# A change to a kernel

A Trainium2 kernel in Tile for eight cores. Each change is traced through the code before it is run; then its result is given, and at the end why.

## The inputs

From the reference program:

~~~python
kernel_name = 'mk_metaformer_d1_conv_nhwc768_r4_41262d'
~~~

The reference program's inputs, by name, type and shape, before any split over the cores:

~~~text
x: bfloat16 [4, 32, 32, 192]
L0_conv_Wq: bfloat16 [192, 192]
L0_conv_bq: bfloat16 [192]
L0_conv_Wk: bfloat16 [192, 192]
L0_conv_bk: bfloat16 [192]
L0_conv_Wv: bfloat16 [192, 192]
L0_conv_bv: bfloat16 [192]
L0_conv_Wp: bfloat16 [192, 192]
L0_conv_bp: bfloat16 [192]
L0_conv_rel_h: bfloat16 [63, 16]
L0_conv_rel_w: bfloat16 [63, 16]
L0_ffn_w1: bfloat16 [768, 192]
L0_ffn_b1: bfloat16 [768]
L0_ffn_alpha_w1: bfloat16 [768]
L0_ffn_alpha_a1: bfloat16 [192]
L0_ffn_w2: bfloat16 [192, 768]
L0_ffn_b2: bfloat16 [192]
L0_ffn_alpha_w2: bfloat16 [192]
L0_ffn_alpha_a2: bfloat16 [768]
~~~

## The kernel

This version passes the check below. Lines that stand in the diff are not repeated here, as marked.

~~~python
import concourse.bass as bass
from concourse import mybir
F32 = mybir.dt.float32
BF = mybir.dt.bfloat16
I8 = mybir.dt.int8
I32 = mybir.dt.int32
# ... lines 7 to 16 stand in the diff
    from contextlib import ExitStack
# ... lines 18 to 362 stand in the diff
~~~

## The check

Each version is built for the chip and then run in the instruction-level simulator with its race detector on. The run must end, and the outputs must be finite and agree with the reference within bounds. A version can fail by a data race, a semaphore race, a deadlock, NaN or inf, wrong values, a read of memory that it has not written, or a refusal by the build. The simulator fills memory that was never written with NaN and refuses most reads of bytes that still belong to an earlier tile. Tile gives a tile its slot at its first write; tiles of one tag take their slots in the order in which the code first writes them, while other ready work may be reordered; a deadlock over slots is found when the kernel is built.

## Change 1, to the kernel above

~~~diff
--- before.py
+++ after.py
@@ -7,10 +7,9 @@
 ACT = mybir.ActivationFunctionType
 OP = mybir.AluOpType
 AX = mybir.AxisListType
+ET = mybir.EngineType
 def input_shard_spec():
     return {"x": (("core_a", "core_b"), None, None, None)}
-def win(ap, dims):
-    return bass.AP(ap.tensor, ap.offset, [list(ap.ap[0])] + [list(d) for d in dims])
 def kernel(tc, ins, outs):
     nc = tc.nc
     pe, dve, act, pool = nc.tensor, nc.vector, nc.scalar, nc.gpsimd
@@ -18,345 +17,413 @@
     with ExitStack() as es:
         sb = es.enter_context(tc.tile_pool(name="sb", bufs=1))
         wk = es.enter_context(tc.tile_pool(name="wk", bufs=2))
-        pp = es.enter_context(tc.tile_pool(name="pp", bufs=6))
+        pp = es.enter_context(tc.tile_pool(name="pp", bufs=8))
         psS = es.enter_context(tc.tile_pool(name="psS", bufs=2, space=bass.MemoryType.PSUM))
         psM = es.enter_context(tc.tile_pool(name="psM", bufs=2, space=bass.MemoryType.PSUM))
-        def S_tile():
-            return psS.tile([128, 3, 512], F32, name="S", tag="S")
-        def M_tile(shape, dt):
-            return psM.tile(shape, dt, name="M", tag="M")
+        psO = es.enter_context(tc.tile_pool(name="psO", bufs=2, space=bass.MemoryType.PSUM))
+        def S_tile(shape=(128, 3, 512), dt=F32):
+            return psS.tile(list(shape), dt, name="S", tag="S")
+        def M_tile(shape=(128, 256), dt=F32):
+            return psM.tile(list(shape), dt, name="M", tag="M")
         xin = ins["x"].rearrange("b h w c -> (b h w) c")
         x = sb.tile([128, 8, 192], BF, name="x")
         xv = xin.rearrange("(p j) c -> p j c", j=8)
         nc.sync.dma_start(out=x[:, 0:4, :], in_=xv[:, 0:4, :])
         nc.scalar.dma_start(out=x[:, 4:8, :], in_=xv[:, 4:8, :])
-        def wload(name, eng):
-            t = sb.tile([96, 2, 192], BF, name=name)
-            eng.dma_start(out=t[:], in_=ins["L0_conv_" + name].rearrange("(k p) n -> p k n", p=96))
+        act.preload_act_table_set("natural_log_exp_and_others")
+        def cload(name, shape, src, eng=nc.sync):
+            t = sb.tile(shape, BF, name=name)
+            eng.dma_start(out=t[:], in_=src)
             return t
-        wq_s = wload("Wq", nc.sync)
-        wk_s = wload("Wk", nc.scalar)
-        spid = nc.sync.partition_id()
-        shalf = spid % 2
-        relw_s = sb.tile([63, 16], BF, name="relw_s")
-        nc.scalar.dma_start(out=relw_s[:], in_=ins["L0_conv_rel_w"][:, :])
-        relh_s = sb.tile([47, 16], BF, name="relh_s")
-        nc.sync.dma_start(out=relh_s[:], in_=ins["L0_conv_rel_h"][bass.ds(shalf * 16, 47), :])
+        wq_s = cload("wq_s", [96, 2, 192], ins["L0_conv_Wq"].rearrange("(k p) n -> p k n", p=96))
+        rel_s = sb.tile([63, 2, 16], BF, name="rel_s")
+        nc.sync.dma_start(out=rel_s[:, 0, :], in_=ins["L0_conv_rel_w"][:, :])
+        nc.sync.dma_start(out=rel_s[:, 1, :], in_=ins["L0_conv_rel_h"][:, :])
+        wk_s = cload("wk_s", [96, 2, 192], ins["L0_conv_Wk"].rearrange("(k p) n -> p k n", p=96))
         ppid = nc.tensor.partition_id()
         phalf = pe.snap((ppid % 2) * 512)
-        wv = sb.tile([128, 2, 192], BF, name="wv")
+        poff = pe.snap(16 - (ppid % 2) * 16)
+        warm = sb.tile([128, 512], BF, name="warm")
+        dve.memset(warm[:].bitcast(I32), 0)
         wqp = sb.tile([128, 2, 12, 32], BF, name="wqp")
         wkp = sb.tile([128, 2, 12, 32], BF, name="wkp")
+        wv = sb.tile([128, 2, 192], BF, name="wv")
         dve.memset(wqp[:].bitcast(I32), 0)
-        dve.memset(wkp[:].bitcast(I32), 0)
-        dve.memset(wv[96:128, 1, :], 0.0)
+        nc.sync.dma_start(out=wqp[96:97, 1, :, 0:16], in_=ins["L0_conv_bq"].rearrange("(o h c) -> o h c", o=1, c=16))
         nc.sync.dma_start(out=wv[0:96], in_=ins["L0_conv_Wv"].rearrange("(k p) n -> p k n", p=96))
-        nc.sync.dma_start(out=wv[112:113, 1, :], in_=ins["L0_conv_bv"][None, :])
-        nc.scalar.dma_start(out=wqp[112:113, 1, :, 0:16], in_=ins["L0_conv_bq"].rearrange("(o h c) -> o h c", o=1, c=16))
-        def bload(name, n, eng):
-            t = sb.tile([128, n], BF, name=name)
-            eng.dma_start(out=t[:], in_=ins[name][None, :].to_broadcast([128, n]))
-            return t
+        nc.sync.dma_start(out=wv[96:97, 1, :], in_=ins["L0_conv_bv"][None, :])
         io = sb.tile([128, 128], I32, name="io")
         pool.iota(io[:], [[1, 128]], base=128, channel_multiplier=-1)
+        ioj = sb.tile([63, 63], I32, name="ioj")
+        pool.iota(ioj[:], [[1, 63]], base=0, channel_multiplier=1)
+        rhw = sb.tile([63, 2, 4, 128], BF, name="rhw")
+        pool.memset(rhw[:].bitcast(I32), 0)
+        xnT = sb.tile([128, 2, 1024], BF, name="xnT")
         ident = sb.tile([128, 128], BF, name="ident")
         dve.tensor_single_scalar(ident[:], io[:], 128.0, OP.is_equal)
+        j62 = sb.tile([63, 63], BF, name="j62")
+        dve.tensor_single_scalar(j62[:], ioj[:], 62.0, OP.is_equal)
         io2 = sb.tile([128, 128], I32, name="io2")
         dve.tensor_single_scalar(io2[:], io[:], 31, OP.bitwise_and)
         i32t = sb.tile([128, 128], BF, name="i32t")
         dve.tensor_single_scalar(i32t[:], io2[:], 0.0, OP.is_equal)
-        ioj = sb.tile([63, 63], I32, name="ioj")
-        pool.iota(ioj[:], [[1, 63]], base=0, channel_multiplier=1)
-        j62 = sb.tile([63, 63], BF, name="j62")
-        dve.tensor_single_scalar(j62[:], ioj[:], 62.0, OP.is_equal)
-        xnT = sb.tile([128, 2, 1024], BF, name="xnT")
-        pool.memset(xnT[96:128, 1, :], 1.0)
-        cx = xnT[96:128, 1, :]
-        pool.affine_select(out=cx, in_=cx, pattern=[[0, 2], [1, 16], [0, 32]], base=0, channel_multiplier=-1,
-                           compare_op=OP.is_equal, fill=0.0)
-        pool.affine_select(out=cx, in_=cx, pattern=[[0, 1024]], base=-16, channel_multiplier=1,
-                           compare_op=OP.not_equal, fill=1.0)
         eps6 = sb.tile([128, 1], F32, name="eps6")
         dve.memset(eps6[:], 1e-6)
         eps5 = sb.tile([128, 1], F32, name="eps5")
         dve.memset(eps5[:], 1e-5)
-        rw = sb.tile([63, 4, 128], BF, name="rw")
-        rh = sb.tile([47, 4, 128], BF, name="rh")
-        pool.memset(rw[:].bitcast(I32), 0)
-        pool.memset(rh[:].bitcast(I32), 0)
-        for h in range(4):
-            pool.tensor_copy(rw[:, h, 32 * h:32 * h + 16], relw_s[:])
-            pool.tensor_copy(rh[:, h, 32 * h:32 * h + 16], relh_s[:])
-        tp = M_tile([128, 8, 64], F32)
-        for h in range(4):
-            pe.matmul(tp[:, h, 0:63], lhsT=rw[:, h, :], rhs=j62[:], start=True, stop=True)
-            pe.matmul(tp[:, 4 + h, 0:47], lhsT=rh[:, h, :], rhs=j62[0:47, 16:63], start=True, stop=True)
-        tr = sb.tile([128, 8, 64], BF, name="tr")
-        act.copy(tr[:, 4:8, 0:47], tp[:, 4:8, 0:47])
-        act.copy(tr[:, 0:4, 0:63], tp[:, 0:4, 0:63])
-        tha = sb.tile([128, 4, 16, 32], BF, name="tha")
-        thb = sb.tile([128, 4, 16, 32], BF, name="thb")
-        idv = ident[:].rearrange("p (h c) -> p h c", c=32)[:, :, 0:16].unsqueeze(2).to_broadcast([128, 4, 16, 16])
-        for h in range(4):
-            idh = ident[:, 32 * h:32 * h + 16].unsqueeze(1).to_broadcast([128, 16, 16])
-            pool.tensor_copy(tha[:, h, :, 0:16], idh)
-            pool.tensor_copy(thb[:, h, :, 0:16], idh)
-            base = tr[:, 4 + h, 0:1]
-            pool.tensor_copy(tha[:, h, :, 16:32], win(base, [[1, 16], [1, 16]]))
-            base = tr[:, 4 + h, 16:17]
-            pool.tensor_copy(thb[:, h, :, 16:32], win(base, [[1, 16], [1, 16]]))
-        pool.tensor_copy(wqp[0:96, :, :, 0:16], wq_s[:].rearrange("p k (h c) -> p k h c", c=16))
-        act.mul(wkp[0:96, :, :, 0:16], wk_s[:].rearrange("p k (h c) -> p k h c", c=16), 0.25)
-        pool.tensor_copy(wkp[96:128, 1, :, 16:32], i32t[96:128, 0:16].unsqueeze(1).to_broadcast([32, 12, 16]))
-        def stats(src, nblk, eps, extra=None):
-            st = sb.tile([128, nblk, 6], F32, name=f"st{nblk}")
-            for j in range(nblk):
-                dve.bn_stats(st[:, j, :], src[:, j, :])
-            mv = sb.tile([128, nblk, 6], F32, name=f"mv{nblk}")
-            s1, dm, m2, var, rs, nb = (mv[:, :, i] for i in range(6))
-            dve.tensor_tensor(s1, st[:, :, 1], st[:, :, 4], OP.add)
-            dve.tensor_tensor(dm, st[:, :, 1], st[:, :, 4], OP.subtract)
-            dve.tensor_tensor(m2, st[:, :, 2], st[:, :, 5], OP.add)
-            dve.tensor_tensor(dm, dm, dm, OP.mult)
-            dve.tensor_scalar(dm, dm, 48.0, None, OP.mult)
-            dve.tensor_tensor(m2, m2, dm, OP.add)
-            act.activation(var, m2, ACT.Ln, bias=eps[:], scale=1.0 / 192)
-            act.activation(rs, var, ACT.Exp, scale=-0.5)
-            if extra is not None:
-                dve.tensor_scalar(rs, rs, extra, None, OP.mult)
-            dve.scalar_tensor_tensor(nb, s1, -0.5, rs, OP.mult, OP.mult)
-            return rs, nb
-        rs, nb = stats(x, 8, eps6)
-        xn = sb.tile([128, 8, 192], BF, name="xn")
-        xnTv = xnT[0:96].rearrange("c k (p j) -> c k j p", j=8)
-        for q in range(2):
-            tp = M_tile([96, 4, 2, 128], BF)
-            for jj in range(4):
-                j = q * 4 + jj
-                dve.tensor_scalar(xn[:, j, :], x[:, j, :], rs[:, j:j + 1], nb[:, j:j + 1], OP.mult, OP.add)
-                for k in range(2):
-                    pe.transpose(tp[:, jj, k, :], xn[:, j, 96 * k:96 * k + 96], ident[:])
-            for k in range(2):
-                (act.copy if k else dve.tensor_copy)(xnTv[:, k, q * 4:q * 4 + 4, :], tp[:, :, k, :])
-        KA = (96, 113)
-        qg = sb.tile([128, 3, 512], BF, name="qg")
-        qps = S_tile()
-        for g in range(3):
-            for k in range(2):
-                pe.matmul(qps[:, g, :], lhsT=wqp[0:KA[k], k, 4 * g:4 * g + 4, :],
-                          rhs=xnT[0:KA[k], k, bass.ds(phalf, 512)], start=k == 0, stop=k == 1)
-        dve.tensor_copy(qg[:, 0:1], qps[:, 0:1])
-        act.copy(qg[:, 1:3], qps[:, 1:3])
-        kg = sb.tile([128, 3, 1024], BF, name="kg")
-        vp = sb.tile([128, 8, 12, 32], BF, name="vp")
-        pool.memset(vp[:, :, :, 16:32], 1.0)
-        def k_proj(g):
-            kps = S_tile()
-            for n in range(2):
-                for k in range(2):
-                    pe.matmul(kps[:, n, :], lhsT=wkp[0:KA[k], k, 4 * g:4 * g + 4, :],
-                              rhs=xnT[0:KA[k], k, 512 * n:512 * n + 512], start=k == 0, stop=k == 1)
-            dve.tensor_copy(kg[:, g, 0:512], kps[:, 0, :])
-            (act.copy if g == 0 else dve.tensor_copy)(kg[:, g, 512:1024], kps[:, 1, :])
-        k_proj(0)
-        qa = sb.tile([128, 3, 512], BF, name="qa")
-        qb = sb.tile([128, 3, 512], BF, name="qb")
-        qw = sb.tile([128, 3, 512], BF, name="qw")
-        qgv = qg[:].rearrange("p g (a w) -> p g a w", w=32)
-        def rel_h(th, dst):
-            ps = S_tile()
-            psv = ps[:].rearrange("p g (a w) -> p g a w", w=32)
-            for a in range(16):
-                for g in range(3):
-                    for h in range(4):
-                        pe.matmul(psv[32 * h:32 * h + 32, g, a, :], lhsT=th[:, h, 15 - a, :], rhs=qgv[:, g, a, :],
-                                  start=True, stop=True)
-            dve.tensor_copy(dst[:, 0:1], ps[:, 0:1])
-            act.copy(dst[:, 1:3], ps[:, 1:3])
-        def rel_w(dst):
-            ps = S_tile()
-            psv = ps[:].rearrange("p g (a w) -> p g a w", w=32)
-            for w in range(32):
-                for g in range(3):
-                    for h in range(4):
-                        pe.matmul(psv[32 * h:32 * h + 32, g, :, w], lhsT=tr[:, h, 31 - w:63 - w], rhs=qgv[:, g, :, w],
-                                  start=True, stop=True)
-            dve.tensor_copy(dst[:, 0:1], ps[:, 0:1])
-            act.copy(dst[:, 1:3], ps[:, 1:3])
-        rel_h(tha, qa)
-        rel_w(qw)
-        rel_h(thb, qb)
-        k_proj(1)
-        k_proj(2)
-        for b2 in range(4):
-            vps = M_tile([128, 2, 192], F32)
-            for i in range(2):
-                b = b2 * 2 + i
-                for k in range(2):
-                    pe.matmul(vps[:, i, :], lhsT=xnT[0:KA[k], k, 128 * b:128 * b + 128], rhs=wv[0:KA[k], k, :],
-                              start=k == 0, stop=k == 1)
-            dve.tensor_copy(vp[:, 2 * b2:2 * b2 + 2, :, 0:16], vps[:].rearrange("p b (h c) -> p b h c", c=16))
-        seq = [(g, b, h) for g in range(3) for b in range(8) for h in range(4)]
-        tiles = [seq[3 * i:3 * i + 3] for i in range(32)]
-        on = sb.tile([128, 3, 512], BF, name="on")
-        O = {}
-        P = {}
-        def scores(t):
-            s = S_tile()
-            for i, (g, b, h) in enumerate(tiles[t]):
-                q = qa if b < 4 else qb
-                r = slice(32 * h, 32 * h + 32)
-                pe.matmul(s[:, i, :], lhsT=kg[r, g, 128 * b:128 * b + 128], rhs=q[r, g, :], start=True, stop=False)
-            for i, (g, b, h) in enumerate(tiles[t]):
-                r = slice(32 * h, 32 * h + 32)
-                pe.matmul(s[:, i, :], lhsT=i32t[r, :], rhs=qw[r, g, :], start=False, stop=True)
-            p = pp.tile([128, 3, 512], BF, name="P", tag="P")
-            act.activation(p[:], s[:], ACT.Exp)
-            P[t] = p
-        def av(t):
-            for i, (g, b, h) in enumerate(tiles[t]):
-                if g not in O:
-                    O[g] = M_tile([128, 512], F32)
-                pe.matmul(O[g][32 * h:32 * h + 32, :], lhsT=vp[:, b, 4 * g + h, :], rhs=P[t][:, i, :],
-                          start=b == 0, stop=b == 7)
-                if b == 7 and h == 3:
-                    normalise(g)
-        def normalise(g):
-            l = wk.tile([128, 512], F32, name="l")
-            dve.stream_shuffle(l[:], O[g][:], [16] * 32)
-            r = wk.tile([128, 512], F32, name="r")
-            if g < 2:
-                dve.reciprocal(r[:], l[:])
-            else:
-                act.activation(r[:], l[:], ACT.Ln)
-                act.activation(r[:], r[:], ACT.Exp, scale=-1.0)
-            dve.tensor_tensor(on[:, g, :], O[g][:], r[:], OP.mult)
-        LAG = 2
-        for t in range(32 + LAG):
-            if t < 32:
-                scores(t)
-            if t >= LAG:
-                av(t - LAG)
-        xo = sb.tile([128, 4, 192], BF, name="xo")
-        nc.sync.dma_start(out=xo[:], in_=xin[bass.ds(shalf * 512, 512), :].rearrange("(p j) c -> p j c", j=4))
+        dve.memset(wkp[:].bitcast(I32), 0)
+        pool.memset(xnT[96:97, 1, :].bitcast(I32), 0x3F803F80)
+        spid = nc.sync.partition_id()
+        shalf = spid % 2
+        xo = sb.tile([128, 2, 2, 192], BF, name="xo")
+        nc.sync.dma_start(out=xo[:], in_=xin[bass.ds(shalf * 512, 512), :].rearrange("(c p j) n -> p c j n", c=2, j=2))
+        w1 = cload("w1", [128, 6, 192], ins["L0_ffn_w1"].rearrange("(p k) c -> p k c", k=6))
+        w2 = cload("w2", [96, 2, 768], ins["L0_ffn_w2"].rearrange("(p k) n -> p k n", k=2))
+        aw1 = cload("aw1", [128, 6], ins["L0_ffn_alpha_w1"].rearrange("(p k) -> p k", k=6))
+        b1 = cload("b1", [128, 6], ins["L0_ffn_b1"].rearrange("(p k) -> p k", k=6))
+        aw2 = cload("aw2", [96, 2], ins["L0_ffn_alpha_w2"].rearrange("(p k) -> p k", k=2))
+        def bload(name, n):
+            return cload(name, [128, n], ins[name][None, :].to_broadcast([128, n]))
         wp = sb.tile([128, 3, 192], BF, name="wp")
         pool.memset(wp[:].bitcast(I32), 0)
         for h in range(4):
             nc.sync.dma_start(out=wp[32 * h:32 * h + 16, :, :],
                               in_=ins["L0_conv_Wp"].rearrange("(g h c) n -> h c g n", h=4, c=16)[h])
-        bp = bload("L0_conv_bp", 192, nc.sync)
-        b2 = bload("L0_ffn_b2", 192, nc.sync)
-        aw2b = bload("L0_ffn_alpha_w2", 192, nc.sync)
-        aa1 = bload("L0_ffn_alpha_a1", 192, nc.sync)
-        aa2 = bload("L0_ffn_alpha_a2", 768, nc.sync)
-        w1 = sb.tile([128, 6, 192], BF, name="w1")
-        nc.sync.dma_start(out=w1[:], in_=ins["L0_ffn_w1"].rearrange("(p k) c -> p k c", k=6))
-        w2 = sb.tile([96, 2, 768], BF, name="w2")
-        nc.sync.dma_start(out=w2[:], in_=ins["L0_ffn_w2"].rearrange("(p k) n -> p k n", k=2))
-        aw1 = sb.tile([128, 6], BF, name="aw1")
-        nc.sync.dma_start(out=aw1[:], in_=ins["L0_ffn_alpha_w1"].rearrange("(p k) -> p k", k=6))
-        b1 = sb.tile([128, 6], BF, name="b1")
-        nc.sync.dma_start(out=b1[:], in_=ins["L0_ffn_b1"].rearrange("(p k) -> p k", k=6))
-        aw2 = sb.tile([96, 2], BF, name="aw2")
-        nc.sync.dma_start(out=aw2[:], in_=ins["L0_ffn_alpha_w2"].rearrange("(p k) -> p k", k=2))
-        a1 = sb.tile([128, 4], F32, name="a1")
-        dve.tensor_reduce(a1[:, 0:1], aa1[:], AX.X, OP.add)
-        dve.tensor_reduce(a1[:, 1:2], aa2[:], AX.X, OP.add)
-        dve.tensor_scalar(a1[:, 0:1], a1[:, 0:1], 1.0 / 192, None, OP.mult)
-        dve.tensor_scalar(a1[:, 1:2], a1[:, 1:2], 1.0 / 768, None, OP.mult)
-        dve.reciprocal(a1[:, 2:4], a1[:, 0:2])
-        a1m, a2m, ia1, ia2 = (a1[:, i:i + 1] for i in range(4))
-        s1 = sb.tile([128, 6], F32, name="s1")
-        dve.tensor_scalar(s1[:], aw1[:], a1m, None, OP.mult)
-        b1f = sb.tile([128, 6], F32, name="b1f")
-        dve.tensor_copy(b1f[:], b1[:])
-        gam = sb.tile([128, 192], F32, name="gam")
-        dve.tensor_scalar(gam[:], aw2b[:], a2m, None, OP.mult)
-        iaw1 = sb.tile([128, 6], F32, name="iaw1")
-        dve.reciprocal(iaw1[:], aw1[:])
-        iaw2 = sb.tile([96, 2], F32, name="iaw2")
-        dve.reciprocal(iaw2[:], aw2[:])
+        bp = bload("L0_conv_bp", 192)
+        b2 = bload("L0_ffn_b2", 192)
+        aw2b = bload("L0_ffn_alpha_w2", 192)
+        aa1 = bload("L0_ffn_alpha_a1", 192)
+        aa2 = bload("L0_ffn_alpha_a2", 768)
+        es.enter_context(tc.manual_schedule(engines={ET.PE, ET.Activation}))
+        wps = S_tile()
+        def warmup(n, w=512):
+            for i in range(n):
+                pe.matmul(wps[:, 0, 0:w], lhsT=warm[:, 0:128], rhs=warm[:, 0:w], start=True, stop=True)
+        warmup(12)
+        for h in range(4):
+            pool.tensor_copy(rhw[:, :, h, 32 * h:32 * h + 16], rel_s[:])
+        tp = M_tile([128, 4, 64])
+        for h in range(4):
+            pe.matmul(tp[:, h, 0:63], lhsT=rhw[:, 0, h, :], rhs=j62[:], start=True, stop=True)
+        trw = sb.tile([128, 4, 64], BF, name="trw")
+        act.copy(trw[:, :, 0:63], tp[:, :, 0:63])
+        tp = M_tile([128, 4, 48])
+        for h in range(4):
+            pe.matmul(tp[:, h, 0:47], lhsT=rhw[:, 1, h, :], rhs=j62[:, bass.ds(poff, 47)], start=True, stop=True)
+        trh = sb.tile([128, 4, 48], BF, name="trh")
+        act.copy(trh[:, :, 0:47], tp[:, :, 0:47])
+        pool.tensor_copy(wqp[0:96, :, :, 0:16], wq_s[:].rearrange("p k (h c) -> p k h c", c=16))
+        pool.tensor_scalar(wkp[0:96, :, :, 0:16], wk_s[:].rearrange("p k (h c) -> p k h c", c=16), 0.25, None, OP.mult)
+        def stats(src, n, eps, name, extra=None):
+            st = sb.tile([128, n, 6], F32, name="st" + name)
+            mv = sb.tile([128, n, 2], F32, name="mv" + name)
+            rn = sb.tile([128, 3, n], F32, name="rn" + name)
+            for j in range(n):
+                dve.bn_stats(st[:, j, :], src(j))
+            for j in range(n):
+                dve.bn_aggr(mv[:, j, :], st[:, j:j + 1, :])
+            lg, rs, nb = rn[:, 0], rn[:, 1], rn[:, 2]
+            act.activation(lg, mv[:, :, 1], ACT.Ln, bias=eps[:])
+            act.activation(rs, lg, ACT.Exp, scale=-0.5)
+            if extra is not None:
+                dve.tensor_scalar(rs, rs, extra, None, OP.mult)
+            dve.scalar_tensor_tensor(nb, mv[:, :, 0], -1.0, rs, OP.mult, OP.mult)
+            return rs, nb
+        xn = sb.tile([128, 8, 192], BF, name="xn")
+        xnTv = xnT[0:96].rearrange("c k (p j) -> c k j p", j=8)
+        for q in range(2):
+            rs, nb = stats(lambda j: x[:, 4 * q + j, :], 4, eps6, f"a{q}")
+            tp = S_tile([96, 2, 4, 128], BF)
+            for jj in range(4):
+                j = q * 4 + jj
+                if jj % 2:
+                    act.activation(xn[:, j, :], x[:, j, :], ACT.Identity, bias=nb[:, jj:jj + 1], scale=rs[:, jj:jj + 1])
+                else:
+                    dve.tensor_scalar(xn[:, j, :], x[:, j, :], rs[:, jj:jj + 1], nb[:, jj:jj + 1], OP.mult, OP.add)
+                for k in range(2):
+                    pe.transpose(tp[:, k, jj, :], xn[:, j, 96 * k:96 * k + 96], ident[:])
+            act.copy(xnTv[:, 0, q * 4:q * 4 + 4, :], tp[:, 0])
+            dve.tensor_copy(xnTv[:, 1, q * 4:q * 4 + 4, :], tp[:, 1])
+        KA = (96, 97)
+        qg = sb.tile([128, 3, 512], BF, name="qg")
+        kg = sb.tile([128, 3, 1024], BF, name="kg")
+        vp = sb.tile([128, 8, 12, 32], BF, name="vp")
+        qh = sb.tile([128, 3, 512], BF, name="qh")
+        qw = sb.tile([128, 3, 512], BF, name="qw")
+        pool.memset(vp[:, :, :, 16:32], 1.0)
+        qga = qg[:].rearrange("p g (a w) -> p g a w", w=32)
+        qha = qh[:].rearrange("p g (a w) -> p g a w", w=32)
+        qwa = qw[:].rearrange("p g (a w) -> p g w a", w=32)
+        def mm_q(ps, g, o, n):
+            for k in range(2):
+                pe.matmul(ps, lhsT=wqp[0:KA[k], k, 4 * g:4 * g + 4, :],
+                          rhs=xnT[0:KA[k], k, bass.ds(phalf + o, n)], start=k == 0, stop=k == 1)
+        def mm_k(ps, g, o, n):
+            for k in range(2):
+                pe.matmul(ps, lhsT=wkp[0:96, k, 4 * g:4 * g + 4, :], rhs=xnT[0:96, k, o:o + n],
+                          start=k == 0, stop=k == 1)
+        def mm_h(ps, g, a0, n):
+            for a in range(n):
+                pe.matmul(ps[:, a, :], lhsT=trh[:, :, 15 - a0 - a:47 - a0 - a], rhs=qga[:, g, a0 + a, :],
+                          start=True, stop=True)
+        def mm_w(ps, g, w0, n):
+            for w in range(n):
+                pe.matmul(ps[:, w, :], lhsT=trw[:, :, 31 - w0 - w:63 - w0 - w], rhs=qga[:, g, :, w0 + w],
+                          start=True, stop=True)
+        s0 = S_tile()
+        mm_q(s0[:, 0, :], 0, 0, 512)
+        dve.tensor_copy(qg[:, 0], s0[:, 0])
+        s1 = S_tile()
+        mm_k(s1[:, 0, :], 0, 0, 512)
+        act.copy(kg[:, 0, 0:512], s1[:, 0])
+        sh = s0[:, 1].rearrange("p (a w) -> p a w", w=32)
+        sw = s0[:, 2].rearrange("p (w a) -> p w a", a=16)
+        mm_w(sw, 0, 0, 32)
+        dve.tensor_copy(qwa[:, 0], sw)
+        mm_h(sh, 0, 0, 16)
+        act.copy(qha[:, 0], sh)
+        mm_k(s1[:, 1, :], 0, 512, 512)
+        dve.tensor_copy(kg[:, 0, 512:1024], s1[:, 1])
+        def job_q(g, i):
+            m = M_tile()
+            mm_q(m[:], g, 256 * i, 256)
+            dve.tensor_copy(qg[:, g, 256 * i:256 * i + 256], m[:])
+        def job_k(g, i):
+            m = M_tile()
+            mm_k(m[:], g, 256 * i, 256)
+            dve.tensor_copy(kg[:, g, 256 * i:256 * i + 256], m[:])
+        def job_h(g, i):
+            m = M_tile([128, 8, 32])
+            mm_h(m, g, 8 * i, 8)
+            dve.tensor_copy(qha[:, g, 8 * i:8 * i + 8], m[:])
+        def job_w(g, i):
+            m = M_tile([128, 16, 16])
+            mm_w(m, g, 16 * i, 16)
+            dve.tensor_copy(qwa[:, g, 16 * i:16 * i + 16], m[:])
+        def job_v(b):
+            m = M_tile([128, 192])
+            for k in range(2):
+                pe.matmul(m[:], lhsT=xnT[0:KA[k], k, 128 * b:128 * b + 128], rhs=wv[0:KA[k], k, :],
+                          start=k == 0, stop=k == 1)
+            dve.tensor_copy(vp[:, b, :, 0:16], m[:].rearrange("p (h c) -> p h c", c=16))
+        W = {}
+        def prep_scalars():
+            a1 = sb.tile([128, 4], F32, name="a1")
+            dve.tensor_reduce(a1[:, 0:1], aa1[:], AX.X, OP.add)
+            dve.tensor_reduce(a1[:, 1:2], aa2[:], AX.X, OP.add)
+            dve.tensor_scalar(a1[:, 0:1], a1[:, 0:1], 1.0 / 192, None, OP.mult)
+            dve.tensor_scalar(a1[:, 1:2], a1[:, 1:2], 1.0 / 768, None, OP.mult)
+            dve.reciprocal(a1[:, 2:4], a1[:, 0:2])
+            a1m, a2m, W["ia1"], W["ia2"] = (a1[:, i:i + 1] for i in range(4))
+            W["s1"] = sb.tile([128, 6], F32, name="s1")
+            dve.tensor_scalar(W["s1"][:], aw1[:], a1m, None, OP.mult)
+            W["b1"] = sb.tile([128, 6], F32, name="b1f")
+            dve.tensor_copy(W["b1"][:], b1[:])
+            W["gam"] = sb.tile([128, 192], F32, name="gam")
+            dve.tensor_scalar(W["gam"][:], aw2b[:], a2m, None, OP.mult)
+            lim = sb.tile([128, 4], F32, name="lim")
+            dve.tensor_scalar(lim[:, 0:1], W["ia2"], 10.0, None, OP.mult)
+            dve.tensor_scalar(lim[:, 1:2], W["ia2"], -10.0, None, OP.mult)
+            dve.tensor_tensor(lim[:, 2:3], lim[:, 0:1], lim[:, 1:2], OP.max)
+            dve.tensor_tensor(lim[:, 3:4], lim[:, 0:1], lim[:, 1:2], OP.min)
+            dve.tensor_scalar(lim[:, 0:1], lim[:, 2:3], 7.0, None, OP.min)
+            W["hi"] = lim[:, 0:1]
+            lo8 = sb.tile([128, 1], I8, name="lo8")
+            dve.tensor_scalar(lo8[:], lim[:, 3:4], -8.0, None, OP.max)
+            dve.tensor_copy(lim[:, 1:2], lo8[:])
+            W["lo"] = lim[:, 1:2]
+            W["iaw1"] = sb.tile([128, 6], F32, name="iaw1")
+            dve.reciprocal(W["iaw1"][:], aw1[:])
+            W["iaw2"] = sb.tile([96, 2], F32, name="iaw2")
+            dve.reciprocal(W["iaw2"][:], aw2[:])
+            W["xr"] = sb.tile([128, 2, 2, 192], F32, name="xr")
+            pool.tensor_tensor(W["xr"][:], xo[:], bp[:].unsqueeze(1).unsqueeze(1).to_broadcast([128, 2, 2, 192]), OP.add)
         w18 = sb.tile([128, 6, 192], I8, name="w18")
         wq1 = sb.tile([128, 6, 192], BF, name="wq1")
         w28 = sb.tile([96, 2, 768], I8, name="w28")
         wq2 = sb.tile([96, 2, 768], BF, name="wq2")
-        for k in range(6):
-            dve.tensor_scalar(w18[:, k], w1[:, k], iaw1[:, k:k + 1], None, OP.mult)
-        for k in range(2):
-            dve.tensor_scalar(w28[:, k], w2[:, k], iaw2[:, k:k + 1], None, OP.mult)
-        dve.tensor_scalar(wq1[:], w18[:], 7.0, -8.0, OP.min, OP.max)
-        dve.tensor_scalar(wq2[:], w28[:], 7.0, -8.0, OP.min, OP.max)
         wq1T = sb.tile([96, 2, 6, 128], BF, name="wq1T")
         wq2T = sb.tile([128, 6, 192], BF, name="wq2T")
-        for c in range(2):
-            tp = M_tile([96, 6, 128], BF)
-            for k in range(6):
-                pe.transpose(tp[:, k, :], wq1[:, k, 96 * c:96 * c + 96], ident[:])
-            dve.tensor_copy(wq1T[:, c], tp[:])
         wq2v = wq2[:].rearrange("p c (h k) -> p c k h", k=6)
         wq2Tv = wq2T[:].rearrange("p k (d c) -> p c k d", c=2)
-        for c in range(2):
-            tp = M_tile([128, 6, 96], BF)
+        def prep_w1(i):
+            for k in (3 * i, 3 * i + 1, 3 * i + 2):
+                dve.tensor_scalar(w18[:, k], w1[:, k], W["iaw1"][:, k:k + 1], None, OP.mult)
+            dve.tensor_scalar(wq1[:, 3 * i:3 * i + 3], w18[:, 3 * i:3 * i + 3], 7.0, -8.0, OP.min, OP.max)
+        def prep_w2(c):
+            dve.tensor_scalar(w28[:, c], w2[:, c], W["iaw2"][:, c:c + 1], None, OP.mult)
+            dve.tensor_scalar(wq2[:, c], w28[:, c], 7.0, -8.0, OP.min, OP.max)
+        def job_w1t(c, i):
+            m = M_tile([96, 3, 128], BF)
+            for kk in range(3):
+                pe.transpose(m[:, kk, :], wq1[:, 3 * i + kk, 96 * c:96 * c + 96], ident[:])
+            dve.tensor_copy(wq1T[:, c, 3 * i:3 * i + 3], m[:])
+        def job_w2t(c, i):
+            m = M_tile([128, 3, 96], BF)
+            for kk in range(3):
+                pe.transpose(m[:, kk, :], wq2v[:, c, 3 * i + kk, :], ident[0:96, 0:96])
+            dve.tensor_copy(wq2Tv[:, c, 3 * i:3 * i + 3], m[:])
+        on = sb.tile([128, 3, 512], BF, name="on")
+        onv = on[:].rearrange("p g (c t j) -> p g c j t", c=2, j=2)
+        t_ = sb.tile([128, 2, 2, 192], F32, name="t_")
+        tb = sb.tile([128, 2, 2, 192], F32, name="tb")
+        xq8 = sb.tile([128, 2, 2, 192], I8, name="xq8")
+        xq = sb.tile([128, 2, 2, 192], BF, name="xq")
+        xqT = sb.tile([96, 2, 2, 256], BF, name="xqT")
+        hq = sb.tile([128, 2, 6, 256], BF, name="hq")
+        yo = sb.tile([128, 2, 2, 192], BF, name="yo")
+        yf = sb.tile([128, 2, 2, 192], F32, name="yf")
+        def tail_proj(c):
+            for j in range(2):
+                m = M_tile([128, 192])
+                for g in range(3):
+                    pe.matmul(m[:], lhsT=onv[:, g, c, j, :], rhs=wp[:, g, :], start=g == 0, stop=g == 2)
+                dve.tensor_tensor(t_[:, c, j], m[:], W["xr"][:, c, j], OP.add)
+            pool.tensor_tensor(tb[:, c], t_[:, c], b2[:].unsqueeze(1).to_broadcast([128, 2, 192]), OP.add)
+            W["ln", c] = stats(lambda j: t_[:, c, j, :], 2, eps5, f"b{c}", extra=W["ia1"])
+            rs, nb = W["ln", c]
+            for j in range(2):
+                dve.tensor_scalar(xq8[:, c, j], t_[:, c, j], rs[:, j:j + 1], nb[:, j:j + 1], OP.mult, OP.add)
+                dve.tensor_scalar(xq[:, c, j], xq8[:, c, j], 7.0, -8.0, OP.min, OP.max)
+        def tail_xqT(c):
+            for k in range(2):
+                m = M_tile([96, 2, 128], BF)
+                for j in range(2):
+                    pe.transpose(m[:, j, :], xq[:, c, j, 96 * k:96 * k + 96], ident[:])
+                dve.tensor_copy(xqT[:, c, k], m[:].rearrange("p j t -> p (j t)"))
+        def tail_ffn1(c):
             for k in range(6):
-                pe.transpose(tp[:, k, :], wq2v[:, c, k, :], ident[0:96, 0:96])
-            dve.tensor_copy(wq2Tv[:, c], tp[:])
-        xr = sb.tile([128, 4, 192], F32, name="xr")
-        pool.tensor_tensor(xr[:], xo[:], bp[:].unsqueeze(1).to_broadcast([128, 4, 192]), OP.add)
-        onv = on[:].rearrange("p g (t j) -> p g j t", j=4)
-        t_ = sb.tile([128, 4, 192], F32, name="t_")
-        for jp in range(2):
-            yps = M_tile([128, 2, 192], F32)
-            for i in range(2):
-                for g in range(3):
-                    pe.matmul(yps[:, i, :], lhsT=onv[:, g, 2 * jp + i, :], rhs=wp[:, g, :], start=g == 0, stop=g == 2)
-            dve.tensor_tensor(t_[:, 2 * jp:2 * jp + 2], yps[:], xr[:, 2 * jp:2 * jp + 2], OP.add)
-        tb = sb.tile([128, 4, 192], F32, name="tb")
-        pool.tensor_tensor(tb[:], t_[:], b2[:].unsqueeze(1).to_broadcast([128, 4, 192]), OP.add)
-        rs, nb = stats(t_, 4, eps5, extra=ia1)
-        xq8 = sb.tile([128, 4, 192], I8, name="xq8")
-        xq = sb.tile([128, 4, 192], BF, name="xq")
-        for j in range(4):
-            dve.tensor_scalar(xq8[:, j], t_[:, j], rs[:, j:j + 1], nb[:, j:j + 1], OP.mult, OP.add)
-        dve.tensor_scalar(xq[:], xq8[:], 7.0, -8.0, OP.min, OP.max)
-        xqT = sb.tile([96, 2, 4, 128], BF, name="xqT")
-        tp = M_tile([96, 2, 4, 128], BF)
-        for j in range(4):
+                m = M_tile()
+                for i in range(2):
+                    pe.matmul(m[:], lhsT=wq1T[:, i, k, :], rhs=xqT[:, c, i], start=i == 0, stop=i == 1)
+                gl = wk.tile([128, 256], F32, name="gl")
+                act.activation(gl[:], m[:], ACT.Gelu, bias=W["b1"][:, k:k + 1], scale=W["s1"][:, k:k + 1])
+                g8 = wk.tile([128, 256], I8, name="g8")
+                dve.tensor_scalar(g8[:], gl[:], W["ia2"], W["hi"], OP.mult, OP.min)
+                dve.tensor_scalar(hq[:, c, k], g8[:], W["lo"], None, OP.max)
+        def tail_ffn2(c):
+            ms = [M_tile([128, 192]) for j in range(2)]
+            for k in range(6):
+                for j in range(2):
+                    pe.matmul(ms[j][:], lhsT=hq[:, c, k, 128 * j:128 * j + 128], rhs=wq2T[:, k, :],
+                              start=k == 0, stop=k == 5)
+            for j in range(2):
+                dve.tensor_tensor(yf[:, c, j], ms[j][:], W["gam"][:], OP.mult)
+                dve.tensor_tensor(yo[:, c, j], yf[:, c, j], tb[:, c, j], OP.add)
+        every = [sb.tile([128, 8, 384], BF, name=f"every{c}") for c in range(2)]
+        ov = outs[0].rearrange("b h w c -> (b h w c)").rearrange("(r c p f) -> c p r f", r=8, c=2, p=128)
+        def tail_gather(c):
+            with tc.collective(replica_groups=[list(range(8))], shared_outs=[every[c][:]], sems=1) as cc:
+                (recv,) = cc.sems
+                cc.remote_dma_broadcast_einops(every[c][:], yo[:, c].rearrange("p j c -> p (j c)"), remote_sem=recv,
+                                               repeat="R p f -> S p R f")
+                cc.wait_inc(recv, 16, acquire=[every[c][:]])
+            if c == 0:
+                nc.sync.dma_start(out=ov[c], in_=every[c][:])
+            else:
+                nc.sync.dma_start(out=ov[c, :, 0:4], in_=every[c][:, 0:4])
+                nc.scalar.dma_start(out=ov[c, :, 4:8], in_=every[c][:, 4:8])
+        seq = [(c, g, b2_, h) for c in range(2) for g in range(3) for b2_ in range(4) for h in range(4)]
+        tiles = [seq[3 * i:3 * i + 3] for i in range(32)]
+        quads = [(c, g, b2_) for c in range(2) for g in range(3) for b2_ in range(4)]
+        O, P = {}, {}
+        def scores(t):
+            s = S_tile()
+            def each():
+                for sub in range(2):
+                    for i, (c, g, bb, h) in enumerate(tiles[t]):
+                        yield (s[:, i, 256 * sub:256 * sub + 256], slice(32 * h, 32 * h + 32), g, 2 * bb + sub,
+                               slice(256 * c, 256 * c + 256))
+            for o, r, g, b, q in each():
+                pe.matmul(o, lhsT=kg[r, g, 128 * b:128 * b + 128], rhs=qg[r, g, q], start=True, stop=False)
+            for o, r, g, b, q in each():
+                pe.matmul(o, lhsT=i32t[r, 4 * b:4 * b + 4].unsqueeze(2).to_broadcast([32, 4, 32]), rhs=qh[r, g, q],
+                          start=False, stop=False)
+            for o, r, g, b, q in each():
+                pe.matmul(o, lhsT=i32t[r, :], rhs=qw[r, g, q], start=False, stop=True)
+            p = pp.tile([128, 3, 512], BF, name="P", tag="P")
+            act.activation(p[:], s[:], ACT.Exp)
+            for i, job in enumerate(tiles[t]):
+                P[job] = p[:, i, :]
+        def av(quad):
+            c, g, bb = quad
+            if bb == 0:
+                O[c, g] = psO.tile([128, 256], F32, name="O", tag="O")
+            for sub in range(2):
+                for h in range(4):
+                    pe.matmul(O[c, g][32 * h:32 * h + 32, :], lhsT=vp[:, 2 * bb + sub, 4 * g + h, :],
+                              rhs=P[c, g, bb, h][:, 256 * sub:256 * sub + 256],
+                              start=bb == 0 and sub == 0, stop=bb == 3 and sub == 1)
+            if bb == 3:
+                normalise(c, g)
+        def normalise(c, g):
+            l = wk.tile([128, 256], F32, name="l")
+            dve.stream_shuffle(l[:], O[c, g][:], [16] * 32)
+            r = wk.tile([128, 256], F32, name="r")
+            if (c, g) != (1, 2):
+                dve.reciprocal(r[:], l[:])
+            else:
+                act.activation(r[:], l[:], ACT.Ln)
+                act.activation(r[:], r[:], ACT.Exp, scale=-1.0)
+            dve.tensor_tensor(on[:, g, 256 * c:256 * c + 256], O[c, g][:], r[:], OP.mult)
+        bg = {}
+        def at(t, f, *a):
+            bg.setdefault(t, []).append((f, a))
+        for b in range(8):
+            at(b // 4, job_v, b)
+        at(1, job_q, 1, 0)
+        at(2, job_k, 1, 0)
+        at(2, job_k, 1, 1)
+        at(3, job_h, 1, 0)
+        at(3, job_w, 1, 0)
+        at(4, job_w, 1, 1)
+        at(5, job_k, 1, 2)
+        at(5, job_k, 1, 3)
+        at(2, job_q, 1, 1)
+        at(6, job_q, 2, 0)
+        at(6, job_q, 2, 1)
+        at(7, job_h, 2, 0)
+        at(7, job_k, 2, 0)
+        at(8, job_w, 2, 0)
+        at(8, job_w, 2, 1)
+        at(9, job_k, 2, 1)
+        at(9, job_k, 2, 2)
+        at(10, job_k, 2, 3)
+        at(11, prep_scalars)
+        at(11, job_h, 1, 1)
+        at(12, job_h, 2, 1)
+        at(12, prep_w1, 0)
+        at(13, prep_w1, 1)
+        at(14, prep_w2, 0)
+        at(15, prep_w2, 1)
+        for i in range(2):
             for c in range(2):
-                pe.transpose(tp[:, c, j, :], xq[:, j, 96 * c:96 * c + 96], ident[:])
-        dve.tensor_copy(xqT[:, 0], tp[:, 0])
-        act.copy(xqT[:, 1], tp[:, 1])
-        hq = sb.tile([128, 6, 512], BF, name="hq")
-        for k2 in range(2):
-            hps = S_tile()
-            for kk in range(3):
-                k = k2 * 3 + kk
-                for c in range(2):
-                    pe.matmul(hps[:, kk, :], lhsT=wq1T[:, c, k, :], rhs=xqT[:, c], start=c == 0, stop=c == 1)
-                gl = wk.tile([128, 512], F32, name="gl")
-                act.activation(gl[:], hps[:, kk, :], ACT.Gelu, bias=b1f[:, k:k + 1], scale=s1[:, k:k + 1])
-                gc = wk.tile([128, 512], F32, name="gc")
-                dve.tensor_scalar(gc[:], gl[:], 10.0, -10.0, OP.min, OP.max)
-                g8 = wk.tile([128, 512], I8, name="g8")
-                dve.tensor_scalar(g8[:], gc[:], ia2, 7.0, OP.mult, OP.min)
-                pool.tensor_scalar(hq[:, k], g8[:], -8.0, None, OP.max)
-        yo = sb.tile([128, 4, 192], BF, name="yo")
-        yf = sb.tile([128, 4, 192], F32, name="yf")
-        for jp in range(2):
-            zps = M_tile([128, 2, 192], F32)
-            for i in range(2):
-                j = 2 * jp + i
-                for k in range(6):
-                    pe.matmul(zps[:, i, :], lhsT=hq[:, k, 128 * j:128 * j + 128], rhs=wq2T[:, k, :],
-                              start=k == 0, stop=k == 5)
-            js = slice(2 * jp, 2 * jp + 2)
-            dve.tensor_tensor(yf[:, js], zps[:], gam[:].unsqueeze(1).to_broadcast([128, 2, 192]), OP.mult)
-            dve.tensor_tensor(yo[:, js], yf[:, js], tb[:, js], OP.add)
-        every = sb.tile([128, 8, 768], BF, name="every")
-        with tc.collective(replica_groups=[list(range(8))], shared_outs=[every[:]], sems=1) as cc:
-            (recv,) = cc.sems
-            cc.remote_dma_broadcast_einops(every[:], yo[:].rearrange("p j c -> p (j c)"), remote_sem=recv,
-                                           repeat="R p f -> S p R f")
-            cc.wait_inc(recv, 16, acquire=[every[:]])
-        ov = outs[0].rearrange("b h w c -> (b h w c)").rearrange("(r p f) -> p r f", r=8, p=128)
-        nc.sync.dma_start(out=ov[:, 0:4], in_=every[:, 0:4])
-        nc.scalar.dma_start(out=ov[:, 4:8], in_=every[:, 4:8])
+                at(16 + i, job_w1t, c, i)
+                at(18 + i, job_w2t, c, i)
+        at(22, tail_proj, 0)
+        at(25, tail_xqT, 0)
+        nq = 0
+        for t in range(32):
+            scores(t)
+            if t % 2 == 1:
+                while nq < 24 and 4 * nq + 3 < 3 * (t - 1):
+                    av(quads[nq])
+                    nq += 1
+            for f, a in bg.get(t, ()):
+                f(*a)
+            if t == 27:
+                act.preload_act_table_set("gelu_and_others")
+                tail_ffn1(0)
+                act.preload_act_table_set("natural_log_exp_and_others")
+            if t == 30:
+                tail_ffn2(0)
+                tail_gather(0)
+        while nq < 24:
+            av(quads[nq])
+            nq += 1
+        tail_proj(1)
+        act.preload_act_table_set("gelu_and_others")
+        tail_xqT(1)
+        tail_ffn1(1)
+        tail_ffn2(1)
+        tail_gather(1)
~~~

### Trace

1. The hunks in order.
- Header: adds `ET`, drops `win`.
- Pools: `pp` goes from 6 to 8 buffers. A third PSUM pool `psO` (bufs=2, tag O) is added. `S_tile` stays 3 x 512 fp32 and `M_tile` defaults to 128 x 256 fp32.
- Loads: `cload`, `rel_s`, and `poff` on the tensor engine; bias rows move from partition 112 to 96. `rhw`, `ioj`, `j62` and `warm` are reordered or new.
- `manual_schedule` for PE and Activation, plus warmup matmuls in an S tile.
- Relative tables `trw`, `trh`; `stats` now uses `bn_aggr`; transposes move to S tiles.
- q, k, h, w and v jobs in M tiles; `qh` and `qw` are separate score terms.
- Weight quantisation is split into jobs and the tail into two token halves c, with two collectives `every0` and `every1`.
- `scores` writes each bank as two 256-column halves; `av` works on quads into O tiles. A background table `bg` sets the order.

2. Relative tables. `j62[p, c]` is 1 where p + c = 62. The old height table read `relh[shalf*16 + 46 - i]`. The new one uses columns `poff + i`, so row 62 - poff - i; with poff = 16 - 16*half that is 46 + 16*half - i, the same row. The largest column is 16 + 47 = 63, in bounds. `trh[:, :, 15-a:47-a]` spans 15..47 at a=0 and 0..32 at a=15, inside the 47 columns written. `trw` spans 31..63 at w=0 and 0..32 at w=31, inside 63. Closed.

3. Bias row. Is `xnT[96:97, 1, :]` a bf16 one? `0x3F803F80` has seven trailing zero bits within 30 bits, so it fits a 24-bit mantissa, and each half is 0x3F80. `KA = (96, 97)` reads rows 0..96 only. `wqp` row 96 is cleared and then loaded by DMA. `wv` row 96 is loaded. `mm_k` reads 96 rows. Closed.

4. Background order. Are the g=1 operands written in time? Group (0,1) starts at sequence index 16, in tile 5. `job_q(1,0)` is at 1, `job_q(1,1)` at 2, `job_h(1,0)` at 3, `job_w` at 3 and 4, `job_k(1,0)` and `job_k(1,1)` at 2. `job_k(1,2)` at 5 serves bb=2 at index 24, tile 8. Group (0,2) starts at index 32, tile 10; its q, h and w jobs end at 8, and `job_k(2,3)` at 10 precedes index 44, tile 14. Half c=1 starts at index 48, tile 16; `job_h(1,1)` and `job_h(2,1)` ran at 11 and 12. `vp` is ready after t=1, and the first `av` is at t=3, since 3 < 6. Closed.

5. Slots in manual order. P: at odd t, `av` covers quads with 4nq+3 < 3(t-1), so tiles about two or three behind are consumed; eight buffers hold them. S: the warmup tile, two transpose tiles, s0 and s1 follow one another, each with its last access emitted before the slot returns. M: `tail_ffn2` holds exactly two. O: one group at a time plus one being normalised. `tail_proj(0)` at 22 needs quad 11: 47 < 48 at t=17, done. No slot cycle appears.

6. PSUM space. The limit is 8 banks of 2 KiB in a partition, 16384 bytes.
- `psS`: 3*512*4 = 6144 bytes, three banks, twice: six banks.
- `psM`: the largest M tile is 256*4 = 1024 bytes; `[96,3,128]` bf16 is 768 and `[128,8,32]` fp32 is 1024.
- `psO`: `[128,256]` fp32 is 1024 bytes.

Raw bytes are 12288 + 2048 + 2048 = 16384, an exact fit. But does a 1024-byte tile take only half a bank? Tile pads a PSUM tile to one bank, and two live tiles never share a bank. So M takes two banks and O two: 6 + 2 + 2 = 10 banks, 20480 bytes against 16384. All three pools are entered on the one `ExitStack` and stay open together. Before the change the sum was 6 + 2 = 8, consistent with padding. The over-subscription follows from the new line `psO = es.enter_context(...)`.

7. If half banks could be packed after all, the next question is the accumulation. The Trainium skill's PSUM page states that a matmul with `first_mm` clears the written-bits of the whole 2 KiB bank on the quadrants it writes. In `scores(0)` the first loop runs sub 0 for i=0,1,2 with `start=True` on columns 0..255, then sub 1 for i=0,1,2 with `start=True` on columns 256..511 of the same banks. Outputs cover all 128 partitions. The sub 1 start clears the bits of columns 0..255. The second loop's first matmul on sub 0 has `start=False`, meets clear bits and overwrites: the key-query product is lost for every even key block. Sub 1 keeps its sum. On a chip the result would be finite and wrong.

8. `tail_ffn2` has the same shape only under packing: `ms[0]` and `ms[1]` start in turn, then accumulate alternately. In separate banks this is sound; in one bank `ms[0]` loses its k=0 term. In `av`, head h writes quadrant h of O, so the four starts touch different quadrants; sound.

9. Operands. `i32t[r, 4b:4b+4]` broadcast to 32 x 4 x 32 selects key row 4b + j for each run of 32 keys, matching 128 keys per block. Matmul row tiles use one head per 32 rows. In a tile, i selects the bank, so different row tiles of one trip go to different banks. GpSimd touches only SBUF: `rhw`, `wqp`, `wkp`, `tb` and `xr`, among others. Each `pe.transpose` output has its input's dtype, bf16.

10. Tail. `stats(..., 2, ...)` writes `mv` and `rn` under a name per half. `hi` and `lo` are written in `prep_scalars` at 11 before `tail_ffn1(0)` at 27. The `ov` view `(r c p f)` has f = 384 and agrees with `xo` as `(c p j)` and `onv` as `(c t j)`. The two collectives use separate outputs and separate contexts, each waiting for 16. No fault found.

11. Weighing. The first fault met would be the PSUM total at build: ten padded banks against eight, on every schedule. Were the half-bank tiles packed instead, the split banks in `scores` would give wrong values on a chip. The deliberate 1024-byte ceiling on M and O leaves some doubt that padding applies as stated. The forecast is a refusal by the build for lack of PSUM space.

Verdict before the run: the build refuses it (chance of passing: 27 in 100).

### Result

The version was refused by the build.

~~~text
AssertionError: matmul: the stationary operand (lhsT) lowers to [[256, 128], [64, 4], [1, 32]], which must be a [K, M] pattern with exactly one free dimension (got 3 dims including the partition dim); slice or rearrange lhsT so its free dims merge (the compiler back end: "RHS AP can only have one free dimension")
~~~

## Trying a fix

The message's lhsT steps, 256 = 4*64 across partitions, then 64 by 4 and 1 by 32, are `trw[:, :, 31 - w0 - w:63 - w0 - w]` in `mm_w`. A 32-column window leaves gaps between heads, so two free dims remain. The new `mm_w` line set it off. `trh` in `mm_h` has the same slip at step 48, and so has the broadcast `i32t[r, 4 * b:4 * b + 4]` in `scores`. Each stationary operand needs one free step. A matmul per head supplies it and keeps each head in its quadrant; the broadcast is stored once as a contiguous table. Two faults behind this one are mended too: the ten padded banks of step 6, and the written-bits of step 7, by closing each half-bank sum before the next starts.

~~~diff
--- before.py
+++ after.py
@@ -20,6 +20,6 @@
         pp = es.enter_context(tc.tile_pool(name="pp", bufs=8))
         psS = es.enter_context(tc.tile_pool(name="psS", bufs=2, space=bass.MemoryType.PSUM))
-        psM = es.enter_context(tc.tile_pool(name="psM", bufs=2, space=bass.MemoryType.PSUM))
-        psO = es.enter_context(tc.tile_pool(name="psO", bufs=2, space=bass.MemoryType.PSUM))
+        psM = es.enter_context(tc.tile_pool(name="psM", bufs=1, space=bass.MemoryType.PSUM))
+        psO = es.enter_context(tc.tile_pool(name="psO", bufs=1, space=bass.MemoryType.PSUM))
         def S_tile(shape=(128, 3, 512), dt=F32):
             return psS.tile(list(shape), dt, name="S", tag="S")
@@ -68,4 +68,6 @@
         i32t = sb.tile([128, 128], BF, name="i32t")
         dve.tensor_single_scalar(i32t[:], io2[:], 0.0, OP.is_equal)
+        ihb = sb.tile([128, 32, 32], BF, name="ihb")
+        dve.tensor_copy(ihb[:], i32t[:, 0:32].unsqueeze(2).to_broadcast([128, 32, 32]))
         eps6 = sb.tile([128, 1], F32, name="eps6")
         dve.memset(eps6[:], 1e-6)
@@ -165,10 +167,12 @@
         def mm_h(ps, g, a0, n):
             for a in range(n):
-                pe.matmul(ps[:, a, :], lhsT=trh[:, :, 15 - a0 - a:47 - a0 - a], rhs=qga[:, g, a0 + a, :],
-                          start=True, stop=True)
+                for h in range(4):
+                    pe.matmul(ps[32 * h:32 * h + 32, a, :], lhsT=trh[:, h, 15 - a0 - a:47 - a0 - a],
+                              rhs=qga[:, g, a0 + a, :], start=True, stop=True)
         def mm_w(ps, g, w0, n):
             for w in range(n):
-                pe.matmul(ps[:, w, :], lhsT=trw[:, :, 31 - w0 - w:63 - w0 - w], rhs=qga[:, g, :, w0 + w],
-                          start=True, stop=True)
+                for h in range(4):
+                    pe.matmul(ps[32 * h:32 * h + 32, w, :], lhsT=trw[:, h, 31 - w0 - w:63 - w0 - w],
+                              rhs=qga[:, g, :, w0 + w], start=True, stop=True)
         s0 = S_tile()
         mm_q(s0[:, 0, :], 0, 0, 512)
@@ -303,11 +307,11 @@
                 dve.tensor_scalar(hq[:, c, k], g8[:], W["lo"], None, OP.max)
         def tail_ffn2(c):
-            ms = [M_tile([128, 192]) for j in range(2)]
-            for k in range(6):
-                for j in range(2):
-                    pe.matmul(ms[j][:], lhsT=hq[:, c, k, 128 * j:128 * j + 128], rhs=wq2T[:, k, :],
+            m = M_tile([128, 2, 256])
+            for j in range(2):
+                for k in range(6):
+                    pe.matmul(m[:, j, 0:192], lhsT=hq[:, c, k, 128 * j:128 * j + 128], rhs=wq2T[:, k, :],
                               start=k == 0, stop=k == 5)
             for j in range(2):
-                dve.tensor_tensor(yf[:, c, j], ms[j][:], W["gam"][:], OP.mult)
+                dve.tensor_tensor(yf[:, c, j], m[:, j, 0:192], W["gam"][:], OP.mult)
                 dve.tensor_tensor(yo[:, c, j], yf[:, c, j], tb[:, c, j], OP.add)
         every = [sb.tile([128, 8, 384], BF, name=f"every{c}") for c in range(2)]
@@ -337,8 +341,5 @@
             for o, r, g, b, q in each():
                 pe.matmul(o, lhsT=kg[r, g, 128 * b:128 * b + 128], rhs=qg[r, g, q], start=True, stop=False)
-            for o, r, g, b, q in each():
-                pe.matmul(o, lhsT=i32t[r, 4 * b:4 * b + 4].unsqueeze(2).to_broadcast([32, 4, 32]), rhs=qh[r, g, q],
-                          start=False, stop=False)
-            for o, r, g, b, q in each():
+                pe.matmul(o, lhsT=ihb[r, 4 * b:4 * b + 4, :], rhs=qh[r, g, q], start=False, stop=False)
                 pe.matmul(o, lhsT=i32t[r, :], rhs=qw[r, g, q], start=False, stop=True)
             p = pp.tile([128, 3, 512], BF, name="P", tag="P")
~~~

Every window now has 32 contiguous columns, and `ihb[r, 4 * b:4 * b + 4, :]` merges into 128. PSUM totals 6 + 1 + 1 = 8 banks. One M slot suffices because `tail_ffn2` now holds a single 2048-byte tile; one O slot waits only for `normalise`, already emitted. Each score half is complete before the other start clears its bits. The remaining risk is a fault further on, in the manual order or the two collectives, never reached by the refused build. Chance of passing: 66 in 100.

The patched version passed the check.

The run confirms that the patched version builds and passes the check; it was not run on a chip. The patch cures the refusal: per-head slices and the stored `ihb` leave one free dimension. It gives up the four-head matmul in `mm_h` and `mm_w`, and the second slot of `psM` and of `psO`. The opening of this section calls the ten banks and the written-bits faults, but no run tested those hunks alone, so the results show neither.

## Why change 1 failed

The deciding rule comes from the message: a stationary operand needs exactly one free dimension. Slicing 32 columns out of each head's longer row leaves a gap, and a broadcast step of 0 cannot merge with a step of 1. Before the change each matmul of a relative table took one head, as in `lhsT=tr[:, h, 31 - w:63 - w]` and `lhsT=th[:, h, 15 - a, :]`, so only one free dimension was left.

On a chip. The build refuses this version, so no program exists and nothing reaches a chip.

The trace in hindsight. Step 6 decided the outcome on PSUM space, which is not what the build refused. Step 11's "The first fault met would be the PSUM total" is false; the first is the `trw` operand. Steps 2 and 9 tested the bounds and meaning of the stationary operands, not their free dimensions. Step 5's "about two or three behind" is short: tile 1 is still read at t=5, four behind, within eight buffers. Step 1's "transposes move to S tiles" holds only for those of `xn`; those of the weights and of `xq` are in M tiles. Step 2's "The largest column is 16 + 47 = 63" names the end of the slice, which is excluded; the largest column read is 62, the last of the 63 in `j62`.

The results leave the ten-bank sum open, since it was never run without the first fault. The patched version lacks it: one M slot and one O slot make 6 + 1 + 1 = 8. Step 7's lost product does not depend on whether M and O pack, since both halves of a score share an S bank by the printed code; this was not run alone. The patched version lacks it because the three matmuls of one half finish before the next half starts in that bank.

To carry over. When a change gives a matmul a sliced or broadcast `lhsT`, write out its [step, count] pairs and check that the free dimensions merge into one: with counts above 1, several contiguous slices, each narrower than its row, do not merge, nor does a step of 0 beside a step of 1.
